# A change to a kernel

A Trainium2 kernel in Tile for eight cores. Each change is traced through the code before it is run; then its result is given, and at the end why.

## The inputs

From the reference program:

~~~python
kernel_name = 'mk_macaron_d1_jaxref_r8_fc5962'
_drawn_inputs = setup_float32
def setup_float32(seed: int=0):
    np.random.seed(seed)
    _w = jnp.asarray
    def _L0_attn_setup():
        import jax, jax.numpy as jnp
        import numpy as np
        B, S, D, H = (2, 256, 128, 16)
        HD = D // H
        MAX_BIAS = 8.0
        def _alibi_bias(T, Sk, dtype):
            slopes = (2.0 ** (-MAX_BIAS / H)) ** jnp.arange(1, H + 1, dtype=dtype)
            qpos = jnp.arange(T)[:, None]
            kpos = jnp.arange(Sk)[None, :]
            rel = -jnp.abs(kpos - qpos).astype(dtype)
            return slopes[:, None, None] * rel[None]
        key = jax.random.key(0)
        ks = jax.random.split(key, 5)
        sc = 1.0 / np.sqrt(D)
        return {'x': jax.random.normal(ks[0], (B, S, D), jnp.float32), 'Wq': jax.random.normal(ks[1], (D, D), jnp.float32) * sc, 'bq': jnp.zeros((D,), jnp.float32), 'Wk': jax.random.normal(ks[2], (D, D), jnp.float32) * sc, 'bk': jnp.zeros((D,), jnp.float32), 'Wv': jax.random.normal(ks[3], (D, D), jnp.float32) * sc, 'bv': jnp.zeros((D,), jnp.float32), 'Wo': jax.random.normal(ks[4], (D, D), jnp.float32) * sc, 'bo': jnp.zeros((D,), jnp.float32)}
    _L0_attn_in = _L0_attn_setup()
    def _L0_ffn_setup():
        import jax, jax.numpy as jnp
        import numpy as np
        B, T, D, E, TOP_K = (4, 512, 128, 8, 2)
        CAPACITY_FACTOR = 1.5
        key = jax.random.key(0)
        k1, k2, k3 = jax.random.split(key, 3)
        x = jax.random.normal(k1, (B, T, D), dtype=jnp.float32)
        Wr = jax.random.normal(k2, (E, D), dtype=jnp.float32) * 0.02
        We = jax.random.normal(k3, (E, D, D), dtype=jnp.float32) * 0.02
        return {'x': x, 'Wr': Wr, 'We': We}
    _L0_ffn_in = _L0_ffn_setup()
    _d = {'L0_attn_x': _L0_attn_in['x'], 'L0_attn_Wq': _L0_attn_in['Wq'], 'L0_attn_bq': _L0_attn_in['bq'], 'L0_attn_Wk': _L0_attn_in['Wk'], 'L0_attn_bk': _L0_attn_in['bk'], 'L0_attn_Wv': _L0_attn_in['Wv'], 'L0_attn_bv': _L0_attn_in['bv'], 'L0_attn_Wo': _L0_attn_in['Wo'], 'L0_attn_bo': _L0_attn_in['bo'], 'L0_ffn_Wr': _L0_ffn_in['Wr'], 'L0_ffn_We': _L0_ffn_in['We']}
    _x0 = _d['L0_attn_x']
    _d['L0_attn_x'] = jax.random.normal(jax.random.fold_in(jax.random.key(0), 1), (16, 512, 128), dtype=_x0.dtype)
    del _x0
    return _d
def setup_float32(seed=0):
    import zlib
    import numpy as np
    out = dict(_drawn_inputs(seed))
    spreads = {'L0_attn_bq': (0.0, 0.333),
     'L0_attn_bk': (0.0, 0.8),
     'L0_attn_bv': (0.0, 0.1),
     'L0_attn_bo': (0.0, 0.1)}
    factors = {}
    for name, (base, spread) in spreads.items():
        noise = np.random.default_rng([zlib.crc32(name.encode()), seed]).standard_normal(out[name].shape)
        drawn = base * np.exp(spread * noise) if base else spread * noise
        out[name] = jnp.asarray(drawn.astype(out[name].dtype))
    for name, factor in factors.items():
        out[name] = (out[name] * factor).astype(out[name].dtype)
    return out
def setup_inputs():
    return {k: jnp.asarray(v).astype(jnp.bfloat16) for k, v in setup_float32(0).items()}
~~~

## The kernel

This version passes the check below. Lines that stand in the diff are not repeated here, as marked.

~~~python
import ml_dtypes
import numpy as np
import concourse.bass as bass
from concourse import mybir
F32 = mybir.dt.float32
BF16 = mybir.dt.bfloat16
ALU = mybir.AluOpType
ACTF = mybir.ActivationFunctionType
P = 128
NT = 4
NB = 2
E = 8
H = 16
HD = 8
CAP = 193.0
EPS = 1e-5
def input_shard_spec():
    return {"L0_attn_x": (("core_a", "core_b", "hbm"), None, None)}
def _consts():
# ... lines 20 to 26 stand in the diff
    w = np.exp(slopes[None, None, :] * (kl - 64 - 128 * dl))
    w[w < 1.2e-38] = 0.0
    winv = np.exp(-slopes[None, :] * (np.arange(P, dtype=np.float64)[:, None] - 64))
    qmask = (np.arange(P)[:, None] % 32 // HD == np.arange(4)[None, :])
    cf = np.concatenate([w.reshape(P, NT * H), winv, qmask], axis=1).astype(np.float32)
    return cb, cf
def bcast(ap, dim, n):
# ... lines 34 to 39 stand in the diff
    out = outs[0]
# ... lines 41 to 285 stand in the diff
~~~

## The check

Each version is built for the chip and then run in the instruction-level simulator with its race detector on. The run must end, and the outputs must be finite and agree with the reference within bounds. A version can fail by a data race, a semaphore race, a deadlock, NaN or inf, wrong values, a read of memory that it has not written, or a refusal by the build. The simulator fills memory that was never written with NaN and refuses most reads of bytes that still belong to an earlier tile. Tile gives a tile its slot at its first write; tiles of one tag take their slots in the order in which the code first writes them, while other ready work may be reordered; a deadlock over slots is found when the kernel is built.

## Change 1, to the kernel above

~~~diff
--- before.py
+++ after.py
@@ -20,7 +20,8 @@
     ident = np.eye(P, dtype=np.float32)
     tri = np.triu(np.ones((P, P), np.float32), 1)
     ones = np.ones((P, P), np.float32)
-    cb = np.concatenate([ident, tri, ones], axis=1).astype(ml_dtypes.bfloat16)
+    cen = ident - 1.0 / P
+    cb = np.concatenate([ident, tri, ones, cen], axis=1).astype(ml_dtypes.bfloat16)
     slopes = (2.0 ** (-8.0 / H)) ** np.arange(1, H + 1, dtype=np.float64)
     kl = np.arange(P, dtype=np.float64)[:, None, None]
     dl = np.arange(NT, dtype=np.float64)[None, :, None]
@@ -34,6 +35,104 @@
     shape = list(ap.shape)
     ap = ap.unsqueeze(dim)
     return ap.to_broadcast(shape[:dim] + [n] + shape[dim:])
+class Plan:
+    LAT = {"PE": 110, "ACT": 140, "DVE": 130, "POOL": 90, "DMA": 0}
+    def __init__(self):
+        self.ops = []
+        self.writer = {}
+        self.readers = {}
+        self.psum = {}
+    def op(self, eng, cost, fn, r=(), w=(), mode=0, boost=0, at=0):
+        o = dict(
+            id=len(self.ops), eng=eng, cost=cost, fn=fn, deps=set(), succ=[], mode=mode,
+            boost=boost, at=at, ps_new=[], ps_use=[],
+        )
+        for k in r:
+            if k in self.writer:
+                o["deps"].add(self.writer[k])
+            self.readers.setdefault(k, set()).add(o["id"])
+        for k in w:
+            if k in self.writer:
+                o["deps"].add(self.writer[k])
+            o["deps"] |= self.readers.pop(k, set())
+            self.writer[k] = o["id"]
+        o["deps"].discard(o["id"])
+        for k in list(r) + list(w):
+            p = k[0] if isinstance(k, tuple) else k
+            if p in self.psum:
+                if not self.psum[p]["users"]:
+                    o["ps_new"].append(p)
+                if o["id"] not in self.psum[p]["users"]:
+                    self.psum[p]["users"].append(o["id"])
+                    o["ps_use"].append(p)
+        self.ops.append(o)
+        return o
+    def bank(self, name, cls):
+        self.psum[name] = dict(cls=cls, users=[], slot=None)
+    def schedule(self, slots):
+        ops = self.ops
+        for o in ops:
+            for d in o["deps"]:
+                ops[d]["succ"].append(o["id"])
+        for o in reversed(ops):
+            o["rank"] = o["cost"] + o["boost"] + max(
+                (self.LAT[o["eng"]] + ops[q]["rank"] for q in o["succ"]), default=0
+            )
+        free = {c: {n: 0 for n in range(k)} for c, k in slots.items()}
+        left = {p: len(v["users"]) for p, v in self.psum.items()}
+        pend = {p: 0 for p in self.psum}
+        ndep = [len(o["deps"]) for o in ops]
+        ready_at = [o["at"] for o in ops]
+        clock = {"PE": 0, "ACT": 0, "DVE": 0, "POOL": 0, "DMA": 0}
+        mode = 0
+        avail = [o["id"] for o in ops if not o["deps"]]
+        order = []
+        while len(order) < len(ops):
+            best = None
+            for n in avail:
+                o = ops[n]
+                t = max(ready_at[n], clock[o["eng"]] if o["eng"] != "DMA" else 0)
+                ok = True
+                for p in o["ps_new"]:
+                    fr = free[self.psum[p]["cls"]]
+                    if not fr:
+                        ok = False
+                        break
+                    t = max(t, min(fr.values()))
+                if not ok:
+                    continue
+                key = (t, -o["rank"], n)
+                if best is None or key < best[0]:
+                    best = (key, n)
+            assert best is not None, "plan is stuck"
+            t0 = best[0][0]
+            n = best[1]
+            o = ops[n]
+            avail.remove(n)
+            for p in o["ps_new"]:
+                fr = free[self.psum[p]["cls"]]
+                slot = min(fr, key=lambda z: (fr[z], z))
+                del fr[slot]
+                self.psum[p]["slot"] = slot
+            cost = o["cost"]
+            if o["eng"] == "PE" and o["mode"] != mode:
+                mode = o["mode"]
+                cost += 108
+            end = t0 + cost
+            clock[o["eng"]] = end
+            o["start"], o["end"] = t0, end
+            for p in o["ps_use"]:
+                left[p] -= 1
+                pend[p] = max(pend[p], end + self.LAT[o["eng"]])
+                if left[p] == 0:
+                    free[self.psum[p]["cls"]][self.psum[p]["slot"]] = pend[p]
+            for q in o["succ"]:
+                ready_at[q] = max(ready_at[q], end + self.LAT[o["eng"]])
+                ndep[q] -= 1
+                if ndep[q] == 0:
+                    avail.append(q)
+            order.append(n)
+        return sorted(order, key=lambda n: (ops[n]["start"], order.index(n)))
 def kernel(tc, ins, outs):
     nc = tc.nc
     x_in = ins["L0_attn_x"]
@@ -41,245 +140,408 @@
     cb_np, cf_np = _consts()
     cb_d = nc.inline_tensor(cb_np, name="cb_d")
     cf_d = nc.inline_tensor(cf_np, name="cf_d")
+    pl = Plan()
+    op = pl.op
     with (
         tc.sbuf_pool(name="const", bufs=1) as cp,
         tc.sbuf_pool(name="keep", bufs=1) as kp,
-        tc.sbuf_pool(name="work", bufs=3) as wk,
-        tc.sbuf_pool(name="pt", bufs=6) as ptp,
-        tc.psum_pool(name="ps_s", bufs=2) as ps_s,
-        tc.psum_pool(name="ps_av", bufs=1) as ps_av,
-        tc.psum_pool(name="ps_m", bufs=3) as ps_m,
+        tc.sbuf_pool(name="pt", bufs=40) as ptp,
+        tc.psum_pool(name="ps", bufs=1) as psp,
     ):
         x_sb = [kp.tile([P, NB, P], BF16, name=f"x{i}") for i in range(NT)]
         xv = x_in[:, :, :].rearrange("b (i p) d -> i p b d", p=P)
-        cb = cp.tile([P, 3 * P], BF16, name="cb")
+        cb = cp.tile([P, 4 * P], BF16, name="cb")
         cf = cp.tile([P, NT * H + H + 4], F32, name="cf")
         wr = cp.tile([P, E], BF16, name="wr")
         we = cp.tile([P, E, P], BF16, name="we")
+        wrc = cp.tile([P, E], BF16, name="wrc")
+        wec = cp.tile([P, E, P], BF16, name="wec")
         wq = cp.tile([P, P], BF16, name="wq")
         wk_ = cp.tile([P, P], BF16, name="wk_")
         wv = cp.tile([P, P], BF16, name="wv")
         wo = cp.tile([P, P], BF16, name="wo")
         bq = cp.tile([P, 1], BF16, name="bq")
         bv = cp.tile([P, 1], BF16, name="bv")
-        bo = cp.tile([P, P], BF16, name="bo")
+        bo = cp.tile([1, P], BF16, name="bo")
         nc.sync.dma_start(x_sb[0][:], xv[0])
         nc.scalar.dma_start(cb[:], cb_d[:, :])
-        nc.gpsimd.dma_start(we[:], ins["L0_ffn_We"][:, :, :].rearrange("e d f -> d e f"))
-        nc.sync.dma_start(wr[:], ins["L0_ffn_Wr"][:, :].rearrange("e d -> d e"))
-        nc.scalar.dma_start(cf[:], cf_d[:, :])
+        nc.sync.dma_start(we[:], ins["L0_ffn_We"][:, :, :].rearrange("e d f -> d e f"))
+        nc.scalar.dma_start(wr[:], ins["L0_ffn_Wr"][:, :].rearrange("e d -> d e"))
         nc.sync.dma_start(x_sb[1][:], xv[1])
         nc.sync.dma_start(wq[:], ins["L0_attn_Wq"][:, :])
-        nc.scalar.dma_start(wk_[:], ins["L0_attn_Wk"][:, :])
+        nc.sync.dma_start(wk_[:], ins["L0_attn_Wk"][:, :])
+        nc.sync.dma_start(bq[:], ins["L0_attn_bq"][:].unsqueeze(1))
+        nc.sync.dma_start(cf[:], cf_d[:, :])
         nc.sync.dma_start(wv[:], ins["L0_attn_Wv"][:, :])
-        nc.sync.dma_start(bq[:], ins["L0_attn_bq"][:].unsqueeze(1))
         nc.sync.dma_start(x_sb[2][:], xv[2])
         nc.sync.dma_start(x_sb[3][:], xv[3])
         nc.sync.dma_start(wo[:], ins["L0_attn_Wo"][:, :])
         nc.sync.dma_start(bv[:], ins["L0_attn_bv"][:].unsqueeze(1))
-        nc.sync.dma_start(bo[:], ins["L0_attn_bo"][:].unsqueeze(0).to_broadcast([P, P]))
+        nc.sync.dma_start(bo[:], ins["L0_attn_bo"][:].unsqueeze(0))
         ident = cb[:, 0:P]
         tri = cb[:, P : 2 * P]
         ones = cb[:, 2 * P : 3 * P]
+        cen = cb[:, 3 * P : 4 * P]
         wtab = cf[:, 0 : NT * H].rearrange("p (t h) -> p t h", h=H)
-        winv = cf[:, NT * H : NT * H + H]
         qmask = cf[:, NT * H + H :]
         mhalf = cp.tile([P, NB], F32, name="mhalf")
-        nc.gpsimd.memset(mhalf[:], -0.5)
         bqf = cp.tile([P, 1], F32, name="bqf")
-        nc.gpsimd.tensor_copy(bqf[:], bq[:])
-        bvb = cp.tile([P, P], BF16, name="bvb")
-        nc.gpsimd.tensor_copy(bvb[:], bv[:].to_broadcast([P, P]))
+        bop = cp.tile([1, P], BF16, name="bop")
         vp = [
             [kp.tile([P, NT - j, H, 10], BF16, name=f"vp{b}_{j}") for j in range(NT)]
             for b in range(NB)
         ]
+        kt = [kp.tile([P, NB, P], BF16, name=f"kt{i}") for i in range(NT)]
+        qm = [kp.tile([P, 4, NB, P], BF16, name=f"qm{i}") for i in range(NT)]
+        x1 = [kp.tile([P, NB, P], BF16, name=f"x1_{i}") for i in range(NT)]
+        x2 = [kp.tile([P, NB, P], BF16, name=f"x2_{i}") for i in range(NT)]
+        mine = [kp.tile([P, NB, P], BF16, name=f"mine{i}") for i in range(NT)]
+        sends = [(0, 0, 2), (1, 0, 2), (2, 0, 2), (3, 0, 1), (3, 1, 2)]
+        every = [
+            kp.tile([P, 8, (b1 - b0) * P], BF16, name=f"every{n}")
+            for n, (i, b0, b1) in enumerate(sends)
+        ]
+        T = {}
+        def sb(name, shape, dt):
+            T[name] = kp.tile(shape, dt, name=name)
+            return T[name]
+        def ps(name, cls, shape, dt):
+            pl.bank(name, cls)
+            def get():
+                if name not in T:
+                    tag = f"{cls}{pl.psum[name]['slot']}"
+                    T[name] = psp.tile(shape, dt, name=name, tag=tag)
+                return T[name]
+            return get
+        def PE(cost, fn, r, w, **kw):
+            op("PE", cost, fn, r, w, **kw)
+        def ACT(cost, fn, r, w, **kw):
+            op("ACT", cost, fn, r, w, **kw)
+        def DVE(cost, fn, r, w, **kw):
+            op("DVE", cost, fn, r, w, **kw)
+        def POOL(cost, fn, r, w, **kw):
+            op("POOL", cost, fn, r, w, **kw)
+        def loaded(at, *keys):
+            op("DMA", 0, lambda: None, (), keys, at=at)
+        loaded(0, "x0")
+        loaded(400, "cb")
+        loaded(700, "wr")
+        loaded(1700, "we")
+        loaded(2200, "x1s")
+        loaded(2800, "wq", "wk")
+        loaded(3000, "bq")
+        loaded(3300, "cf")
+        loaded(3600, "wv")
+        loaded(4300, "x2s")
+        loaded(4700, "x3s")
+        loaded(5200, "wo", "bv", "bo")
+        xkey = ["x0", "x1s", "x2s", "x3s"]
+        POOL(60, lambda: nc.gpsimd.memset(mhalf[:], -0.5), [], ["mhalf"], boost=9000)
+        g = ps("wrp", "m", [P, E], F32)
+        PE(60, lambda g=g: nc.tensor.matmul(g()[:], cen, wr[:], start=True, stop=True),
+           ["cb", "wr"], ["wrp"])
+        DVE(85, lambda g=g: nc.vector.tensor_copy(wrc[:], g()[:]), ["wrp"], ["wrc"])
+        for hf in range(2):
+            g = ps(f"wep{hf}", "m", [P, 4, P], F32)
+            sl = slice(4 * hf, 4 * hf + 4)
+            PE(250, lambda g=g, sl=sl: nc.tensor.matmul(
+                g()[:], cen, we[:, sl, :], start=True, stop=True), ["cb", "we"], [f"wep{hf}"])
+            ACT(478, lambda g=g, sl=sl: nc.scalar.copy(wec[:, sl, :], g()[:]),
+                [f"wep{hf}"], [f"wec{hf}"])
+        POOL(124, lambda: nc.gpsimd.tensor_copy(bqf[:], bq[:]), ["bq"], ["bqf"])
         for j in range(NT):
             for b in range(NB):
-                nc.gpsimd.memset(vp[b][j][:, :, :, 9:10], 1.0)
-                nc.gpsimd.tensor_copy(
-                    vp[b][j][:, :, :, 8:9], wtab[:, 0 : NT - j, :].unsqueeze(3)
-                )
-        bo_bc = cp.tile([P, P], F32, name="bo_bc")
-        kt = [kp.tile([P, NB, P], BF16, name=f"kt{i}") for i in range(NT)]
-        qm = [[kp.tile([P, 4, P], BF16, name=f"qm{b}_{i}") for i in range(NT)] for b in range(NB)]
-        x1b = [kp.tile([P, NB, P], F32, name=f"x1b{i}") for i in range(NT)]
-        x2 = [kp.tile([P, NB, P], F32, name=f"x2_{i}") for i in range(NT)]
-        mine = kp.tile([P, NT, NB, P], BF16, name="mine")
-        sels = {}
-        def layernorm_T(xin, tagp):
-            st = wk.tile([P, NB, 6], F32, name="st")
-            mv = wk.tile([P, NB, 2], F32, name="mv")
-            for b in range(NB):
-                nc.vector.bn_stats(st[:, b, :], xin[:, b, :])
-            for b in range(NB):
-                nc.vector.bn_aggr(mv[:, b, :], st[:, b, :])
-            rs = wk.tile([P, NB], F32, name="rs")
-            nc.gpsimd.tensor_scalar(rs[:], mv[:, :, 1], EPS, None, ALU.add)
-            nc.gpsimd.tensor_tensor(rs[:], rs[:], mhalf[:], ALU.pow)
-            xn = wk.tile([P, NB, P], BF16, name="xn")
-            for b in range(NB):
-                nc.vector.tensor_scalar(
-                    xn[:, b, :], xin[:, b, :], mv[:, b, 0:1], rs[:, b : b + 1],
-                    ALU.subtract, ALU.mult,
-                )
-            tp = ps_m.tile([P, NB, P], BF16, name="tp", tag="m")
-            for b in range(NB):
-                nc.tensor.transpose(tp[:, b, :], xn[:, b, :], ident)
-            xt = wk.tile([P, NB, P], BF16, name="xt" + tagp)
-            nc.vector.tensor_copy(xt[:], tp[:])
+                n = (NT - j) * 71
+                POOL(n, lambda j=j, b=b: nc.gpsimd.memset(vp[b][j][:, :, :, 9:10], 1.0),
+                     [], [f"vp{b}{j}c"])
+                POOL(n, lambda j=j, b=b: nc.gpsimd.tensor_copy(
+                    vp[b][j][:, :, :, 8:9], wtab[:, 0 : NT - j, :].unsqueeze(3)),
+                    ["cf"], [f"vp{b}{j}c"])
+        g = ps("bops", "m", [1, P], F32)
+        def f_bop(g=g):
+            nc.tensor.matmul(g()[:], bv[:], wo[:], start=True, stop=False)
+            nc.tensor.matmul(g()[:], ident[0:1, 0:1], bo[:], start=False, stop=True)
+        PE(120, f_bop, ["bv", "wo", "bo", "cb"], ["bops"])
+        ACT(160, lambda g=g: nc.scalar.copy(bop[:], g()[:]), ["bops"], ["bop"])
+        def stats(t, x, xk, bs):
+            n = len(bs)
+            st = sb(f"{t}st", [P, n, 6], F32)
+            mv = sb(f"{t}mv", [P, n, 2], F32)
+            ve = sb(f"{t}ve", [P, n], F32)
+            rs = sb(f"{t}rs", [P, n], F32)
+            for a, b in enumerate(bs):
+                DVE(202, lambda a=a, b=b: nc.vector.bn_stats(st[:, a, :], x[:, b, :]),
+                    [xk(b)], [f"{t}st{a}"])
+            for a, b in enumerate(bs):
+                DVE(75, lambda a=a: nc.vector.bn_aggr(mv[:, a, :], st[:, a, :]),
+                    [f"{t}st{a}"], [f"{t}mv{a}"])
+            mvk = [f"{t}mv{a}" for a in range(n)]
+            DVE(70, lambda: nc.vector.tensor_scalar(ve[:], mv[:, :, 1], EPS, None, ALU.add),
+                mvk, [f"{t}ve"])
+            POOL(664, lambda: nc.gpsimd.tensor_tensor(rs[:], ve[:], mhalf[:, 0:n], ALU.pow),
+                 [f"{t}ve", "mhalf"], [f"{t}rs"])
+            return mv, rs
+        def transposed(t, src, srck, bs, eng):
+            n = len(bs)
+            g = ps(f"{t}tp", "m", [P, n, P], BF16)
+            xt = sb(f"{t}xt", [P, n, P], BF16)
+            for a, b in enumerate(bs):
+                PE(70, lambda a=a, b=b: nc.tensor.transpose(g()[:, a, :], src[:, b, :], ident),
+                   [srck(b), "cb"], [(f"{t}tp", a)])
+            tk = [(f"{t}tp", a) for a in range(n)]
+            if eng == "ACT":
+                ACT(51 + 107 * n, lambda: nc.scalar.copy(xt[:], g()[:]), tk, [f"{t}xt"])
+            else:
+                DVE(66 + 67 * n, lambda: nc.vector.tensor_copy(xt[:], g()[:]), tk, [f"{t}xt"])
             return xt
-        def moe(key, i, xin, xout):
-            xt = layernorm_T(xin, "m")
-            lg = ps_m.tile([P, NB, E], F32, name="lg", tag="m")
-            for b in range(NB):
-                nc.tensor.matmul(lg[:, b, :], xt[:, b, :], wr[:], start=True, stop=True)
-            m8 = wk.tile([P, NB, 8], F32, name="m8")
-            for b in range(NB):
-                nc.vector.max(m8[:, b, :], lg[:, b, :])
-            sel = kp.tile([P, NB, E], BF16, name=f"sel{key}{i}")
-            sels[key, i] = sel
-            nc.vector.tensor_tensor(
-                sel[:], lg[:], m8[:, :, 1:2].to_broadcast([P, NB, E]), ALU.is_ge
-            )
-            dl = wk.tile([P, NB, E], F32, name="dl")
-            nc.vector.tensor_tensor(
-                dl[:], lg[:], m8[:, :, 0:1].to_broadcast([P, NB, E]), ALU.subtract
-            )
-            pos = ps_m.tile([P, NB, E], F32, name="pos", tag="m")
-            for j in range(i + 1):
-                nc.tensor.matmul(
-                    pos[:], tri if j == i else ones, sels[key, j][:],
-                    start=(j == 0), stop=(j == i),
-                )
-            ex = wk.tile([P, NB, E], F32, name="ex")
-            nc.scalar.activation(ex[:], dl[:], ACTF.Exp)
-            es = wk.tile([P, NB, E], F32, name="es")
-            nc.vector.tensor_tensor(es[:], ex[:], sel[:], ALU.mult)
-            den = wk.tile([P, NB], F32, name="den")
-            nc.vector.tensor_reduce(den[:], es[:], axis=mybir.AxisListType.X, op=ALU.add)
-            rd = wk.tile([P, NB], F32, name="rd")
-            nc.vector.reciprocal(rd[:], den[:])
-            gk = wk.tile([P, NB, E], F32, name="gk")
-            nc.vector.scalar_tensor_tensor(gk[:], pos[:], CAP, es[:], ALU.is_lt, ALU.mult)
-            g = wk.tile([P, NB, E], F32, name="g")
-            nc.vector.scalar_tensor_tensor(
-                g[:], gk[:], 0.5, rd[:].unsqueeze(2).to_broadcast([P, NB, E]),
-                ALU.mult, ALU.mult,
-            )
-            yg = wk.tile([P, E, NB, P], BF16, name="yg")
-            for b in range(NB):
+        def moe(key, i, bs, x, xk, xo, xok, eng_t, eng_o, act_e):
+            t = f"{key}{i}{bs[0]}"
+            n = len(bs)
+            mv, rs = stats(t, x, xk, bs)
+            xt = transposed(t, x, xk, bs, eng_t)
+            lg = ps(f"{t}lg", "m", [P, n, E], F32)
+            def f_lg():
+                for a in range(n):
+                    nc.tensor.matmul(lg()[:, a, :], xt[:, a, :], wrc[:], start=True, stop=True)
+            PE(60 * n, f_lg, [f"{t}xt", "wrc"], [f"{t}lg"])
+            m8 = sb(f"{t}m8", [P, n, 8], F32)
+            for a in range(n):
+                DVE(73, lambda a=a: nc.vector.max(m8[:, a, :], lg()[:, a, :]),
+                    [f"{t}lg"], [f"{t}m8{a}"])
+            m8k = [f"{t}m8{a}" for a in range(n)]
+            sel = sb(f"{t}sel", [P, n, E], BF16)
+            DVE(85, lambda: nc.vector.tensor_tensor(
+                sel[:], lg()[:], m8[:, :, 1:2].to_broadcast([P, n, E]), ALU.is_ge),
+                m8k + [f"{t}lg"], [f"{t}sel"])
+            mid = sb(f"{t}mid", [P, n], F32)
+            DVE(70, lambda: nc.vector.tensor_tensor(mid[:], m8[:, :, 0], m8[:, :, 1], ALU.add),
+                m8k, [f"{t}mid"])
+            dd = sb(f"{t}dd", [P, n, E], F32)
+            DVE(85, lambda: nc.vector.scalar_tensor_tensor(
+                dd[:], mid[:].unsqueeze(2).to_broadcast([P, n, E]), -0.5, lg()[:],
+                ALU.mult, ALU.add), [f"{t}mid", f"{t}lg"], [f"{t}dd"])
+            rsb = rs[:].unsqueeze(2).to_broadcast([P, n, E])
+            dr = sb(f"{t}dr", [P, n, E], F32)
+            DVE(85, lambda: nc.vector.tensor_tensor(dr[:], dd[:], rsb, ALU.mult),
+                [f"{t}dd", f"{t}rs"], [f"{t}dr"])
+            th = sb(f"{t}th", [P, n, E], F32)
+            ACT(107, lambda: nc.scalar.activation(th[:], dr[:], ACTF.Tanh), [f"{t}dr"], [f"{t}th"])
+            pos = ps(f"{t}pos", "m", [P, n, E], F32)
+            prev = []
+            for j in range(i):
+                both = T[f"{key}{j}0sel"]
+                prev.append((both[:, bs[0] : bs[0] + n, :], f"{key}{j}0sel"))
+            def f_pos():
+                for m, (ap, _) in enumerate(prev):
+                    nc.tensor.matmul(pos()[:], ones, ap, start=(m == 0), stop=False)
+                nc.tensor.matmul(pos()[:], tri, sel[:], start=(not prev), stop=True)
+            PE(50 * (i + 1), f_pos, [f"{t}sel", "cb"] + [k for _, k in prev], [f"{t}pos", f"{t}posd"])
+            gs = sb(f"{t}gs", [P, n, E], F32)
+            DVE(85, lambda: nc.vector.scalar_tensor_tensor(
+                gs[:], pos()[:], CAP, sel[:], ALU.is_lt, ALU.mult),
+                [f"{t}pos", f"{t}sel"], [f"{t}gs"])
+            gr = sb(f"{t}gr", [P, n, E], F32)
+            DVE(85, lambda: nc.vector.scalar_tensor_tensor(
+                gr[:], gs[:], 0.25, rsb, ALU.mult, ALU.mult), [f"{t}gs", f"{t}rs"], [f"{t}gr"])
+            gt = sb(f"{t}g", [P, n, E], F32)
+            DVE(85, lambda: nc.vector.scalar_tensor_tensor(
+                gt[:], th[:], 1.0, gr[:], ALU.add, ALU.mult), [f"{t}th", f"{t}gr"], [f"{t}g"])
+            yg = sb(f"{t}yg", [P, E, n, P], BF16)
+            ygk = []
+            for a in range(n):
                 for hf in range(2):
-                    y = ps_m.tile([P, 4, P], F32, name="y", tag="m")
-                    nc.tensor.matmul(
-                        y[:], xt[:, b, :], we[:, 4 * hf : 4 * hf + 4, :], start=True, stop=True
-                    )
-                    nc.vector.tensor_tensor(
-                        yg[:, 4 * hf : 4 * hf + 4, b, :], y[:],
-                        g[:, b, 4 * hf : 4 * hf + 4].unsqueeze(2).to_broadcast([P, 4, P]),
-                        ALU.mult,
-                    )
-            mo = ps_m.tile([P, NB, P], F32, name="mo", tag="m")
-            for e in range(E):
-                nc.tensor.matmul(
-                    mo[:], ident, yg[:, e, :, :], start=(e == 0), stop=(e == E - 1)
-                )
-            nc.vector.tensor_tensor(xout, xin[:], mo[:], ALU.add)
-        def qkv(i, x1):
-            xt = layernorm_T(x1, "a")
-            nc.gpsimd.tensor_tensor(
-                x1b[i][:], x1[:], bo_bc[:].unsqueeze(1).to_broadcast([P, NB, P]), ALU.add
-            )
-            qk = ps_m.tile([P, 2, NB, P], F32, name="qk", tag="m")
-            nc.tensor.matmul(qk[:, 0], wq[:], xt[:], start=True, stop=True)
-            nc.tensor.matmul(qk[:, 1], wk_[:], xt[:], start=True, stop=True)
-            nc.vector.tensor_copy(kt[i][:], qk[:, 1])
-            for b in range(NB):
-                nc.vector.scalar_tensor_tensor(
-                    qm[b][i][:], qk[:, 0, b, :].unsqueeze(1).to_broadcast([P, 4, P]),
-                    bqf[:], qmask.unsqueeze(2).to_broadcast([P, 4, P]), ALU.add, ALU.mult,
-                )
-            v = ps_m.tile([P, NB, P], F32, name="v", tag="m")
-            for b in range(NB):
-                nc.tensor.matmul(v[:, b, :], xt[:, b, :], wv[:], start=True, stop=True)
-            for b in range(NB):
-                nd = NT - i
-                vb = v[:, b, :].rearrange("p (h d) -> p h d", d=HD)
-                nc.vector.tensor_tensor(
+                    yk = f"{t}y{a}{hf}"
+                    y = ps(yk, "m", [P, 4, P], F32)
+                    PE(230, lambda a=a, hf=hf, y=y: nc.tensor.matmul(
+                        y()[:], xt[:, a, :], wec[:, 4 * hf : 4 * hf + 4, :],
+                        start=True, stop=True), [f"{t}xt", f"wec{hf}", f"{t}posd"], [yk])
+                    na = act_e if hf == 1 else 0
+                    if na < 4:
+                        nd = 4 - na
+                        k = f"{t}yg{a}{hf}d"
+                        ygk.append(k)
+                        DVE(69 + 133 * nd, lambda a=a, hf=hf, y=y, nd=nd: nc.vector.tensor_tensor(
+                            yg[:, 4 * hf : 4 * hf + nd, a, :], y()[:, 0:nd, :],
+                            gt[:, a, 4 * hf : 4 * hf + nd].unsqueeze(2).to_broadcast([P, nd, P]),
+                            ALU.mult), [f"{t}g", yk], [k])
+                    for q in range(4 - na, 4):
+                        k = f"{t}yg{a}{hf}{q}"
+                        ygk.append(k)
+                        e = 4 * hf + q
+                        ACT(251, lambda a=a, e=e, q=q, y=y: nc.scalar.activation(
+                            yg[:, e, a, :], y()[:, q, :], ACTF.Copy, scale=gt[:, a, e : e + 1]),
+                            [f"{t}g", yk], [k])
+            mo = ps(f"{t}mo", "m", [P, n, P], F32)
+            b0 = bs[0]
+            def f_mo():
+                nc.tensor.matmul(mo()[:], ident, x[:, b0 : b0 + n, :], start=True, stop=False)
+                for e in range(E):
+                    nc.tensor.matmul(mo()[:], ident, yg[:, e, :, :], start=False, stop=(e == E - 1))
+            PE((30 + 55 * n) * 9, f_mo, ygk + [xk(b) for b in bs] + ["cb"], [f"{t}mo"])
+            okeys = [xok(b) for b in bs]
+            if eng_o == "ACT":
+                ACT(51 + 107 * n, lambda: nc.scalar.copy(xo[:, b0 : b0 + n, :], mo()[:]),
+                    [f"{t}mo"], okeys)
+            else:
+                DVE(69 + 133 * n, lambda: nc.vector.tensor_copy(xo[:, b0 : b0 + n, :], mo()[:]),
+                    [f"{t}mo"], okeys)
+        def qkv(i, bs, eng_t, eng_k, qeng):
+            t = f"q{i}{bs[0]}"
+            n = len(bs)
+            b0 = bs[0]
+            x = x1[i]
+            xk = lambda b: f"x1_{i}{b}"
+            mv, rs = stats(t, x, xk, bs)
+            xn = sb(f"{t}xn", [P, NB, P], BF16)
+            for a, b in enumerate(bs):
+                DVE(223, lambda a=a, b=b: nc.vector.tensor_scalar(
+                    xn[:, b, :], x[:, b, :], mv[:, a, 0:1], rs[:, a : a + 1],
+                    ALU.subtract, ALU.mult), [xk(b), f"{t}mv{a}", f"{t}rs"], [f"{t}xn{b}"])
+            xt = transposed(t, xn, lambda b: f"{t}xn{b}", bs, eng_t)
+            qp = ps(f"{t}qk", "m", [P, 2, n, P], F32)
+            PE(30 + 55 * n, lambda: nc.tensor.matmul(qp()[:, 0], wq[:], xt[:], start=True, stop=True),
+               [f"{t}xt", "wq"], [(f"{t}qk", 0)])
+            PE(30 + 55 * n, lambda: nc.tensor.matmul(qp()[:, 1], wk_[:], xt[:], start=True, stop=True),
+               [f"{t}xt", "wk"], [(f"{t}qk", 1)])
+            kk = [f"kt{i}{b}" for b in bs]
+            if eng_k == "ACT":
+                ACT(51 + 107 * n, lambda: nc.scalar.copy(kt[i][:, b0 : b0 + n, :], qp()[:, 1]),
+                    [(f"{t}qk", 1)], kk)
+            else:
+                DVE(69 + 133 * n, lambda: nc.vector.tensor_copy(kt[i][:, b0 : b0 + n, :], qp()[:, 1]),
+                    [(f"{t}qk", 1)], kk)
+            if qeng == "DVE":
+                for a, b in enumerate(bs):
+                    DVE(663, lambda a=a, b=b: nc.vector.scalar_tensor_tensor(
+                        qm[i][:, :, b, :], qp()[:, 0, a, :].unsqueeze(1).to_broadcast([P, 4, P]),
+                        bqf[:], qmask.unsqueeze(2).to_broadcast([P, 4, P]), ALU.add, ALU.mult),
+                        [(f"{t}qk", 0), "bqf", "cf"], [f"qm{i}{b}{c}" for c in range(4)])
+            else:
+                qs = sb(f"{t}qs", [P, n, P], BF16)
+                ACT(144 + 107 * n, lambda: nc.scalar.activation(
+                    qs[:], qp()[:, 0], ACTF.Identity, bias=bqf[:]),
+                    [(f"{t}qk", 0), "bqf"], [f"{t}qs"])
+                for c in range(4):
+                    POOL(100 + 130 * n, lambda c=c: nc.gpsimd.tensor_scalar(
+                        qm[i][:, c, b0 : b0 + n, :], qs[:], qmask[:, c : c + 1], None, ALU.mult),
+                        [f"{t}qs", "cf"], [f"qm{i}{b}{c}" for b in bs])
+            vps = ps(f"{t}v", "m", [P, n, P], F32)
+            for a in range(n):
+                PE(70, lambda a=a: nc.tensor.matmul(
+                    vps()[:, a, :], xt[:, a, :], wv[:], start=True, stop=True),
+                    [f"{t}xt", "wv"], [(f"{t}v", a)])
+            nd = NT - i
+            for a, b in enumerate(bs):
+                DVE(69 + 133 * nd, lambda a=a, b=b: nc.vector.tensor_tensor(
                     vp[b][i][:, :, :, 0:8],
-                    vb.unsqueeze(1).to_broadcast([P, nd, H, HD]),
-                    wtab[:, 0:nd, :].unsqueeze(3).to_broadcast([P, nd, H, HD]),
-                    ALU.mult,
-                )
-        def attn(i, b):
-            av = ps_av.tile([P, H, 10], F32, name="av")
-            n = 0
-            for j in range(i + 1):
-                for hf in range(2):
-                    s = ps_s.tile([P, 2, 4, P], F32, name="s")
+                    vps()[:, a, :].rearrange("p (h d) -> p h d", d=HD).unsqueeze(1)
+                    .to_broadcast([P, nd, H, HD]),
+                    wtab[:, 0:nd, :].unsqueeze(3).to_broadcast([P, nd, H, HD]), ALU.mult),
+                    [(f"{t}v", a), "cf"], [f"vp{b}{i}"])
+        def attn(i, b, eng_e):
+            t = f"t{i}{b}"
+            av = ps(f"{t}av", "av", [P, H, 10], F32)
+            steps = [(j, hf) for j in range(i + 1) for hf in range(2)]
+            for m, (j, hf) in enumerate(steps):
+                sk = f"{t}s{j}{hf}"
+                s = ps(sk, "s", [P, 2, 4, P], F32)
+                def f_s(j=j, hf=hf, s=s):
                     for g2 in range(2):
                         r = 32 * (2 * hf + g2)
                         nc.tensor.matmul(
-                            s[:, g2], kt[j][r : r + 32, b, :], qm[b][i][r : r + 32, :, :],
+                            s()[:, g2], kt[j][r : r + 32, b, :], qm[i][r : r + 32, :, b, :],
                             start=True, stop=True,
                         )
+                PE(440, f_s, [f"kt{j}{b}"] + [f"qm{i}{b}{c}" for c in range(4)], [sk], mode=1)
+                pk = f"{t}p{j}{hf}"
+                def f_e(s=s, pk=pk):
                     pt = ptp.tile([P, 8, P], BF16, name="pt")
+                    T[pk] = pt
                     nc.scalar.activation(
-                        pt[:], s[:].rearrange("p a c q -> p (a c) q"), ACTF.Exp,
+                        pt[:], s()[:].rearrange("p a c q -> p (a c) q"), ACTF.Exp,
                         scale=float(HD) ** -0.5,
                     )
-                    if j == i:
-                        nc.gpsimd.affine_select(
-                            out=pt[:], in_=pt[:], pattern=[[0, 8], [1, P]],
-                            compare_op=ALU.is_ge, fill=0.0, base=0, channel_multiplier=-1,
-                        )
+                ACT(904, f_e, [sk], [pk])
+                if j == i:
+                    POOL(1100, lambda pk=pk: nc.gpsimd.affine_select(
+                        out=T[pk][:], in_=T[pk][:], pattern=[[0, 8], [1, P]],
+                        compare_op=ALU.is_ge, fill=0.0, base=0, channel_multiplier=-1),
+                        [pk], [pk])
+                def f_av(m=m, j=j, hf=hf, pk=pk):
                     for hh in range(8):
                         h = 8 * hf + hh
                         nc.tensor.matmul(
-                            av[:, h, :], pt[:, hh, :], vp[b][j][:, i - j, h, :],
-                            start=(n == 0), stop=(n == 16 * (i + 1) - 1),
+                            av()[:, h, :], T[pk][:, hh, :], vp[b][j][:, i - j, h, :],
+                            start=(m == 0 and hh == 0), stop=(m == len(steps) - 1 and hh == 7),
                             skip_group_check=True,
                         )
-                        n += 1
-            rc = wk.tile([P, H], F32, name="rc")
-            nc.vector.reciprocal(rc[:], av[:, :, 8])
-            o = wk.tile([P, H, HD], BF16, name="o")
-            nc.vector.tensor_tensor(
-                o[:], av[:, :, 0:8], rc[:].unsqueeze(2).to_broadcast([P, H, HD]), ALU.mult
-            )
-            ot_ps = ps_m.tile([P, P], BF16, name="ot_ps", tag="m")
-            nc.tensor.transpose(ot_ps[:], o[:].rearrange("p h d -> p (h d)"), ident)
-            ot = wk.tile([P, P], BF16, name="ot")
-            nc.vector.tensor_copy(ot[:], ot_ps[:])
-            wo_ps = ps_m.tile([P, P], F32, name="wo_ps", tag="m")
-            nc.tensor.matmul(wo_ps[:], ot[:], wo[:], start=True, stop=True)
-            nc.vector.tensor_tensor(x2[i][:, b, :], x1b[i][:, b, :], wo_ps[:], ALU.add)
-        x1 = [kp.tile([P, NB, P], F32, name=f"x1_{i}") for i in range(NT)]
-        moe("a", 0, x_sb[0], x1[0][:])
-        bop = ps_m.tile([P, P], F32, name="bop", tag="m")
-        nc.tensor.matmul(bop[:], bvb[:], wo[:], start=True, stop=True)
-        nc.vector.tensor_tensor(bo_bc[:], bop[:], bo[:], ALU.add)
-        qkv(0, x1[0])
-        for i in range(NT):
-            for b in range(NB):
-                attn(i, b)
-            if i + 1 < NT:
-                moe("a", i + 1, x_sb[i + 1], x1[i + 1][:])
-                qkv(i + 1, x1[i + 1])
-            moe("b", i, x2[i], mine[:, i])
-        every = kp.tile([P, 8, NT * NB * P], BF16, name="every")
+                PE(240, f_av, [pk, f"vp{b}{j}", f"vp{b}{j}c"], [f"{t}av"])
+            rc = sb(f"{t}rc", [P, H], F32)
+            DVE(165, lambda: nc.vector.reciprocal(rc[:], av()[:, :, 8]), [f"{t}av"], [f"{t}rc"])
+            o = sb(f"{t}o", [P, H, HD], BF16)
+            DVE(202, lambda: nc.vector.tensor_tensor(
+                o[:], av()[:, :, 0:8], rc[:].unsqueeze(2).to_broadcast([P, H, HD]), ALU.mult),
+                [f"{t}av", f"{t}rc"], [f"{t}o"])
+            otp = ps(f"{t}otp", "m", [P, P], BF16)
+            PE(70, lambda: nc.tensor.transpose(otp()[:], o[:].rearrange("p h d -> p (h d)"), ident),
+               [f"{t}o", "cb"], [f"{t}otp"])
+            ot = sb(f"{t}ot", [P, P], BF16)
+            if eng_e == "ACT":
+                ACT(160, lambda: nc.scalar.copy(ot[:], otp()[:]), [f"{t}otp"], [f"{t}ot"])
+            else:
+                DVE(133, lambda: nc.vector.tensor_copy(ot[:], otp()[:]), [f"{t}otp"], [f"{t}ot"])
+            wop = ps(f"{t}wo", "m", [P, P], F32)
+            def f_wo():
+                nc.tensor.matmul(wop()[:], ident, x1[i][:, b, :], start=True, stop=False)
+                nc.tensor.matmul(wop()[:], ones[0:1, :], bop[:], start=False, stop=False)
+                nc.tensor.matmul(wop()[:], ot[:], wo[:], start=False, stop=True)
+            PE(200, f_wo, [f"{t}ot", "wo", "bop", "cb", f"x1_{i}{b}"], [f"{t}wo"])
+            if eng_e == "ACT":
+                ACT(160, lambda: nc.scalar.copy(x2[i][:, b, :], wop()[:]), [f"{t}wo"], [f"x2_{i}{b}"])
+            else:
+                DVE(202, lambda: nc.vector.tensor_copy(x2[i][:, b, :], wop()[:]),
+                    [f"{t}wo"], [f"x2_{i}{b}"])
+        groups = [list(range(8))]
+        ov = out[:, :, :].rearrange("(r b) (i p) d -> i b p r d", b=NB, p=P)
         with tc.collective(
-            replica_groups=[list(range(8))], shared_outs=[every[:]], sems=1
+            replica_groups=groups, shared_outs=[e[:] for e in every], sems=len(sends)
         ) as cc:
-            (recv,) = cc.sems
-            cc.remote_dma_broadcast_einops(
-                every[:], mine[:].rearrange("p i b d -> p (i b d)"),
-                remote_sem=recv, repeat="R p f -> S p R f",
-            )
-            cc.wait_inc(recv, 16, acquire=[every[:]])
-        ov = out[:, :, :].rearrange("(r b) (i p) d -> r p i b d", b=NB, p=P)
-        engs = [nc.sync, nc.scalar]
-        for r in range(8):
-            ev = every[:, r, :].rearrange("p (i b d) -> p i b d", b=NB, d=P)
-            for b in range(NB):
-                engs[(r + b) % 2].dma_start(out=ov[r, :, :, b], in_=ev[:, :, b])
+            def send(n):
+                i, b0, b1 = sends[n]
+                def f_send():
+                    cc.remote_dma_broadcast_einops(
+                        every[n][:], mine[i][:, b0:b1, :].rearrange("p b d -> p (b d)"),
+                        remote_sem=cc.sems[n], repeat="R p f -> S p R f",
+                    )
+                    cc.wait_inc(cc.sems[n], 16, acquire=[every[n][:]])
+                    for b in range(b0, b1):
+                        nc.sync.dma_start(
+                            out=ov[i, b], in_=every[n][:, :, (b - b0) * P : (b - b0 + 1) * P]
+                        )
+                POOL(100, f_send, [f"mine{i}{b}" for b in range(b0, b1)], [f"send{n}"])
+            for i in range(NT):
+                early = i == 0
+                moe("a", i, [0, 1], x_sb[i], lambda b, i=i: xkey[i], x1[i],
+                    lambda b, i=i: f"x1_{i}{b}", "ACT" if i < 2 else "DVE",
+                    "ACT", 3 if i < 2 else 1)
+                qkv(i, [0, 1], "ACT" if i < 2 else "DVE", "ACT", "DVE" if early else "POOL")
+            for i in range(NT):
+                for b in range(NB):
+                    attn(i, b, "ACT" if i == 3 and b == 1 else "DVE")
+                x2k = lambda b, i=i: f"x2_{i}{b}"
+                mk = lambda b, i=i: f"mine{i}{b}"
+                if i < NT - 1:
+                    moe("b", i, [0, 1], x2[i], x2k, mine[i], mk, "DVE", "DVE", 1)
+                    send(i)
+                else:
+                    moe("b", i, [0], x2[i], x2k, mine[i], mk, "DVE", "DVE", 1)
+                    send(NT - 1)
+                    moe("b", i, [1], x2[i], x2k, mine[i], mk, "ACT", "ACT", 3)
+                    send(NT)
+            order = pl.schedule({"s": 2, "m": 3, "av": 1})
+            ET = mybir.EngineType
+            with tc.manual_schedule(
+                engines={ET.PE, ET.Activation, ET.DVE, ET.Pool}
+            ):
+                for n in order:
+                    pl.ops[n]["fn"]()
~~~

### Trace

1. The hunks in order.
   - `_consts` appends `cen`, so `cb` becomes [P, 512].
   - A new class `Plan` records ops with keys, schedules them over slot classes s, m and av, and returns a global order.
   - `kernel` changes pools: one PSUM pool with `bufs=1` and tags `s0 s1 m0 m1 m2 av0`, a `pt` pool of 40, and all other tiles in `kp`. The load order changes, and `wrc`, `wec` and `bop` are new.
   - `moe`, `qkv` and `attn` become recorded ops. The gate becomes a tanh, and residuals go through the PE in bf16.
   - One broadcast of `mine` becomes five, each with its own semaphore, `every[n]` and output DMAs.
   - Emission runs under `tc.manual_schedule` for PE, Activation, DVE and Pool.

2. Constants. `cen = ident - 1.0 / P` has entries 127/128 and -1/128, both exact in bf16. The matmul `cen, wr` gives column-centred weights, so uncentred `x` times `wrc` equals centred `x` times `wr`. `rs` is positive, so the top two of the raw `lg` stay the top two. This closes.

3. Gate. `mid` is the sum of the top two logits, and `dd = lg - mid/2`, half the difference of the two. `th = tanh(dd*rs)`, and `0.25*(1+th)*rs` is half a two-way softmax times `rs`. The old code had `0.5*es*rd` on a normalised input. These agree, and unselected experts are zeroed by `gs`.

4. PSUM space. An `s` tile [P,2,4,P] F32 is 4096 bytes, two banks, and two tags make four. `m` tiles are at most 2048 bytes, so three banks. `av` is 640 bytes, one bank. The total is eight, which fits.

5. `pt` count. The steps are 2*(1+2+3+4) for each of two b, so 40 tiles against `bufs=40`, and no slot is reused. `vp` columns 8 and 9 are written under `vp{b}{j}c`, and the `f_av` op reads both that key and `vp{b}{j}`. `qm` on Pool writes the keys that `f_s` reads, and its source `qs` is SBUF, which Pool may touch. The Trainium skill's PSUM page bars GpSimd from PSUM, and no Pool op here names a PSUM tile.

6. Accumulation. `f_av` starts only at `m == 0 and hh == 0`. Later heads find cleared bits and overwrite, as the PSUM page describes for disjoint columns. Every `f_av` writes key `{t}av`, so the chain is ordered by m. This closes.

7. Collective. The five sends use five `cc.sems`, each waited at 16 once, with separate destinations. `f_send` depends on `mine{i}{b}` for exactly the sent b. No semaphore is shared.

8. Closures. Loop lambdas bind `a=a, b=b, q=q, y=y`. `f_lg`, `f_pos` and `f_mo` close over per-call locals. `prev` for `b31` takes `both[:, 1:2, :]` of the two-wide `b{j}0sel`. This closes.

9. Slot bookkeeping in `Plan`. In `op`: `if not self.psum[p]["users"]: o["ps_new"].append(p)`. Only the first recorded user of a bank asks for a slot. In `schedule`, only `for p in o["ps_new"]` restrains an op. Can a second writer run before the first? In `transposed` the writes are keyed `(f"{t}tp", a)`, so a=1 has a different key from a=0 and no dependency on it. The same holds for `(f"{t}qk", 0)` and `(f"{t}qk", 1)`, and for `(f"{t}v", a)`.

10. First trip by the planner's numbers. `a00` transposes become ready at 400 with all m slots free: a=0 takes m0 at 400-470, a=1 runs 470-540. Order holds. `wrp` takes m1 at 700, `lg` takes m2 at 1085. At 1700 `wep0` takes m0, and at 1950 `wep1` takes m1. At 2200 `x1s` arrives, m2 is free since 2091, and the `a10` transposes take it in order. So the early trips close.

11. A middle trip. From about 2900 on, `y` tiles, `lg`, `pos`, `qk`, `v`, `mo`, `otp` and `wo` all share three m slots. Each `y` holds one until 601 units of DVE (for `hf == 1`, its shared DVE and ACT reads) have passed, while the PE is mostly idle. Take `q00v`: both matmuls become ready together. If no m slot is free, a=0 gets `ok = False`; if one frees later, its t is raised. The a=1 op has an empty `ps_new`, so its t is just the PE clock, and it is picked first. Nothing in `schedule` checks that the bank has a slot.

12. Does that matter, since the slot is filled in before emission? `get()` runs after `schedule`, so the tag exists. But the tile is created and first written at the a=1 position, earlier than the point where the planner granted the slot. If only the previous holder's DVE or ACT read remains, and that read does not stand behind work that waits for the a=1 write, the PE merely stalls. If another tile X is given that slot between a=1 and a=0, X's first write comes after the a=1 write in emission. With one buffer per tag, X must wait for the release of the early tile, whose release needs a=0 on the PE behind X. That is a cycle.

13. Can X come between? The slot goes by `(t, -rank, n)`. A low-ranked a=0 loses to high-ranked ops. The `b` group transposes and the `v` matmuls of an early group sit beside `y`, `lg` and `qk` of later `a` groups, whose chains reach all of `attn(3)`. For `b00tp`, a=0 can keep losing while a=1 goes as soon as `x2_01` is ready. Nine MoE calls and four `qkv` calls give many chances. The full plan is too long to run by hand, so this is likely rather than certain.

14. A milder form: `b` `tp` a=0 may take a slot and hold it until the other batch's attention ends, which itself needs m slots for `otp` and `wo`. Three such holders would meet `plan is stuck`; fewer only narrow the pool and increase contention.

15. Weighing. Values, bank counts, semaphores and operands close. The open fault is the unguarded second writer of an m bank. Under a fixed PE order and one buffer per tag it would show as a slot cycle found at build, ahead of any numeric fault. The forecast is a deadlock, with a fair chance that the plan happens to avoid the overlap.

Verdict before the run: it deadlocks (chance of passing: 46 in 100).

### Result

The version passed the check.

## Why change 1 passed

A near version deadlocked:

~~~text
concourse.bass_interp.DeadlockException: Deadlock detected!
Tile pt_831 (needed by I-832, InstActivation from kernel.py::461) is waiting for a slot of tag 'pt' (without tag= or offset=, a tile's tag is its name) of pool 'pt' (bufs=14); all of that tag's slots are held by pt_719, pt_724, pt_736, pt_750, pt_755, pt_760, pt_765, pt_771, pt_777, pt_783, pt_794, pt_808, pt_821, pt_826.
Tile t11s11_839 (needed by I-840, InstMatmult from kernel.py::452) is waiting for a slot of tag 's1' of pool 'ps' (bufs=1); all of that tag's slots are held by t01s01_828.
If the tiles on a line above must be live at the same time, raise bufs= for their tag or give some of them another tag.
[cut]
~~~

From that version to this one:

~~~diff
--- before.py
+++ after.py
@@ -146,5 +146,5 @@
         tc.sbuf_pool(name="const", bufs=1) as cp,
         tc.sbuf_pool(name="keep", bufs=1) as kp,
-        tc.sbuf_pool(name="pt", bufs=14) as ptp,
+        tc.sbuf_pool(name="pt", bufs=40) as ptp,
         tc.psum_pool(name="ps", bufs=1) as psp,
     ):
@@ -188,5 +188,4 @@
         bqf = cp.tile([P, 1], F32, name="bqf")
         bop = cp.tile([1, P], BF16, name="bop")
-        warm = cp.tile([P, 1], F32, name="warm")
         vp = [
             [kp.tile([P, NT - j, H, 10], BF16, name=f"vp{b}_{j}") for j in range(NT)]
~~~

The easiest break is the one resource that `Plan` does not model. `schedule` receives slots only for `{"s": 2, "m": 3, "av": 1}`, while `f_e` takes a `pt` tile at each exponential and only the later `f_av` matmuls free it. With one `av` slot, other groups' exponentials run ahead and their tiles wait.

`tc.sbuf_pool(name="pt", bufs=40)` closes this. Each b makes 2+4+6+8 = 20 tiles, 40 over two, so no `pt` slot is ever reused and no exponential waits for one.

With `bufs=14` the message shows the other outcome. All 14 slots are held and the activation I-832 lacks `pt_831`. The matmul I-840 wants `s1`, held by `t01s01_828`. I-832 is likely the exponential that reads `t01s01`, and the `f_av` matmuls that would free `pt` tiles likely stand behind I-840 in the manually fixed PE order. The `warm` line is inert. The rule, slots held until their last reader in a fixed order, comes from the code and the message. The near version gives no program, so nothing reaches a chip.

The trace in hindsight. Step 1 misplaced some tiles: the constants and weights, `wrc`, `wec` and `bop` among them, are in `cp`, not in `kp`. Step 5 was right: 40 tiles against 40 slots. Steps 9, 11 and 12 read the planner correctly, and step 13 went wrong. The gap is real: `for p in o["ps_new"]` restrains only a bank's first user, so an a=1 write may be planned without a slot. A deadlock also needs work caught behind a blocked write to that slot: for example another tile placed there between a=1 and a=0, as in step 12, or an earlier holder that still needs PE work after a=1, which step 12 left out. Step 13 called the first likely without producing one such pair, though `schedule` is deterministic and every cost is printed. The passing version still has the gap; its build found no cycle, so this plan does not turn it into a deadlock.

The `s` and `av` classes lack the gap: `f_s` is one op, and every `f_av` writes one key, so the first user comes first.

Step 10 left out `a00pos`, which becomes ready before 2200 and bids for the same m slots, so its walk did not close what it claimed. Step 15 then rested on possibility alone.

To carry over. When a manual schedule fixes engine order, list every tag whose slots the planner does not model and compare its `bufs` with the number of tiles of that tag. A planner gap counts as a likely deadlock only once a tile is shown in that slot whose order with the two writes closes a cycle.
